# A change to a kernel

A Trainium2 kernel in raw Bass. Each change is traced through the code before it is run; then its result is given, and at the end why.

## The inputs

The reference program's inputs, by name, type and shape:

~~~text
L0_attn_x: float32 [8, 512, 128]
L0_attn_w_qkv: float32 [128, 384]
L0_attn_w_out: float32 [128, 128]
L0_attn_b_out: float32 [128]
L0_ffn_w_gate: float32 [352, 128]
L0_ffn_w_up: float32 [352, 128]
L0_ffn_w_down: float32 [128, 352]
L1_attn_Wq: float32 [128, 128]
L1_attn_bq: float32 [128]
L1_attn_Wk: float32 [128, 128]
L1_attn_bk: float32 [128]
L1_attn_Wv: float32 [128, 128]
L1_attn_bv: float32 [128]
L1_attn_Wo: float32 [128, 128]
L1_attn_bo: float32 [128]
L1_ffn_Wr1: float32 [128, 32]
L1_ffn_br1: float32 [32]
L1_ffn_Wr2: float32 [32, 8]
L1_ffn_br2: float32 [8]
L1_ffn_Ws1: float32 [128, 512]
L1_ffn_bs1: float32 [512]
L1_ffn_Ws2: float32 [512, 128]
L1_ffn_bs2: float32 [128]
L1_ffn_We1: float32 [8, 128, 512]
L1_ffn_be1: float32 [8, 512]
L1_ffn_We2: float32 [8, 512, 128]
L1_ffn_be2: float32 [8, 128]
~~~

## The kernel

This version passes the check below. Parts that the changes do not touch are left out, as marked.

~~~python
import concourse.bass as bass
from concourse import mybir
from concourse.alu_op_type import AluOpType as ALU
from contextlib import ExitStack
FP32 = mybir.dt.float32
BF16 = mybir.dt.bfloat16
I32 = mybir.dt.int32
U32 = mybir.dt.uint32
ACT = mybir.ActivationFunctionType
AX = mybir.AxisListType
P = 128
B, T = 8, 512
NT = T // P
NH, HD = 16, 8
NP = 3
SK = NP * NP * HD
SKM = SK + 2
VW = HD + 1
HG = 4
NG = NH // HG
NB = NG // 2
F0 = 352
FC = [(0, 128), (128, 128), (256, 96)]
QB = 16
NE, FE = 9, 512
EC = FE // P
EPS = 1e-5
SCALE = 1.0 / float(HD) ** 0.5
NRING, NACC, NMX = 2, 2, 2
NEX = 3
NPAIR = NH * NT // 2
SLOTS = NG * NT
LEAD = 3
XT_SLOT, QK_SLOT, HT_SLOT = 6, 8, 12
# ... lines 35 to 39 left out
TWO_ONES = 1.0 + 127 * 2.0 ** -16
def head(g, j):
    return (g // 2 * HG + j) * 2 + g % 2
class Ring:
    def __init__(self, banks, ahead, turn, last):
        self.banks = banks
        self.uses = {"ahead": ahead, "turn": turn, "last": last}
        self.index = {part: {name: n for n, name in enumerate(names)} for part, names in self.uses.items()}
    def count(self, part, bank, until=None):
        n = len(self.uses[part]) if until is None else until
        return len(range(bank, n, self.banks))
    def at(self, part, it, name):
        n = self.index[part][name]
        bank = n % self.banks
        before = self.count(part, bank, n)
        if part != "ahead":
            before = it * self.count("turn", bank) + (self.count("ahead", bank) + before)
        return bank, before
    def start(self, part, it, bank):
        return 0 if part == "ahead" else it * self.count("turn", bank) + self.count("ahead", bank)
def maxima_of_chunk(e, c):
    r = []
    for layer, by_expert, before in ((0, M0_BY_EXPERT, M0_IN_PROJECTION), (1, M1_BY_EXPERT, 0)):
        n, first = by_expert[e], before + sum(by_expert[:e])
        r += [(layer, first + i) for i in range(n * c // EC, n * (c + 1) // EC)]
    return r
def maxima_of_slot(k):
    first = 2 * (M0_IN_PROJECTION + sum(M0_BY_EXPERT))
    left, slots = 2 * NPAIR - first, M0_SLOT - 1
    n = [] if k == 0 or k >= M0_SLOT else range(first + left * (k - 1) // slots, first + left * k // slots)
    return [(i // NT, i % NT) for i in n]
def ring_uses():
    def ffn_up(t):
        return [("gate", t), ("up", t)]
    def attention_out(l, after_sums=(), after_oT=(), after_aT=()):
        return [*after_sums, *[("oT", l, t) for t in range(0, NT, 2)], *after_oT, ("aT", l), *after_aT, ("out", l)]
    def turn(last):
        r = [] if last else ["xT0", "q0", "k0"]
        r += ["hT0", "hT1", "hT2", "down"]
        if last:
            r += attention_out(0) + ["xT1"]
        else:
            r += attention_out(0, ["xqT", "v0"], ffn_up(0), ffn_up(1)) + ffn_up(2) + ffn_up(3) + ["xT1"]
        r += ["v1", "q1", "k1", "r1", ("H", 0, 0), "lg"]
        for e in range(NE):
            if e == 3:
                r += ["wT"]
            for c in range(EC):
                if (e, c) == M1_CHUNK:
                    r += ["m1"]
                if (e, c) != (0, 0):
                    r += [("H", e, c)]
        for k in range(SLOTS):
            if k == M0_SLOT and not last:
                r += ["m0"]
            r += [] if last else [("T", *tile) for tile in maxima_of_slot(k)]
        return r + attention_out(1)
    def lead():
        return [("E", 0, k, i) for k in range(LEAD) for i in range(HG // 2)]
    def pairs(last):
        r = [("E", 0, k, i) for k in range(LEAD, SLOTS) for i in range(HG // 2)]
        r += [] if last else [("M", 0, pair) for pair in range(M0_IN_PROJECTION)]
        for e in range(NE):
            for c in range(EC):
                r += [("M", *m) for m in maxima_of_chunk(e, c) if m[0] == 1 or not last]
        r += [("E", 1, k, i) for k in range(SLOTS) for i in range(HG // 2)]
        return r if last else r + lead()
    ahead = ["xT0", "q0", "k0", "v0", "wg", "wu", "wd", "xqT"]
    for t in range(NT):
        ahead += ffn_up(t)
    ahead += ["m0_low", "m0_high"]
    acc = [("pv", 0, n) for n in range(NB)]
    for e in range(NE):
        acc += (["mb"] if e == 3 else []) + ([("o", e - 1)] if e else [])
    acc += [("o", NE - 1)] + [("pv", 1, n) for n in range(NB)]
    return (Ring(NRING, ahead, turn(False), turn(True)), Ring(NACC, [], acc, acc),
            Ring(NMX, [("M", 0, pair) for pair in range(NPAIR)] + lead(), pairs(False), pairs(True)))
def two_layers(nc, x, w_qkv, w_out0, b_out0, w_gate, w_up, w_down, wqT, wkT, wvT, woT, bq, bk, bv, bo,
               wr1, br1, wr2, br2, w1, b1, w2, b2, scratch, out):
    ring, accs, mxs = ring_uses()
    ctx = ExitStack()
    with ctx:
        def sb(name, shape, dt=FP32):
            return ctx.enter_context(nc.sbuf_tensor(name, shape, dt))
        def sem(name):
            return ctx.enter_context(nc.semaphore(name))
# ... lines 126 to 149 left out
        parts = sb("parts", [P, NP, 2, T], BF16)
        vs = [sb("vs0", [P, NT, NH, 2 * VW]), sb("vs1", [P, NT, NH, 2 * VW])]
        qs = [sb("qs0", [P, NH, T], BF16), sb("qs1", [P, NH, T], BF16)]
        ks = [sb("ks0", [P, NH, T], BF16), sb("ks1", [P, NH, T], BF16)]
        nm = [sb("nm0", [P, NT, NH]), sb("nm1", [P, NT, NH])]
        nm_hl = sb("nm_hl", [NH, 2, T], BF16)
# ... lines 156 to 167 left out
        NQ = T // QB
# ... lines 169 to 176 left out
        rb = [ctx.enter_context(nc.psum_tensor(f"ring{i}", [P, 512], FP32)) for i in range(NRING)]
        acc = [ctx.enter_context(nc.psum_tensor(f"sums{i}", [P, 512], FP32)) for i in range(NACC)]
        mx = [ctx.enter_context(nc.psum_tensor(f"mx{i}", [P, 2, 512], FP32)) for i in range(NMX)]
# ... lines 180 to 183 left out
        mx_free = [sem(f"mx_free{i}") for i in range(NMX)]
# ... lines 185 to 187 left out
        fp4_done, ones_set = sem("fp4_done"), sem("ones_set")
        x_in, x_used = sem("x_in"), sem("x_used")
        var_ready = [sem("var_ready0"), sem("var_ready1")]
        rstd_ready = [sem("rstd_ready0"), sem("rstd_ready1")]
        xn_ready = [sem("xn_ready0"), sem("xn_ready1")]
        res_ready = sem("res_ready")
        qk_split, p3_ready = sem("qk_split"), sem("p3_ready")
        scratch_out = sem("scratch_out")
        stack_in = [sem("stack_in0"), sem("stack_in1")]
        low_stack_in = sem("low_stack_in")
        nm_row_in = [sem("nm_row_in0"), sem("nm_row_in1")]
        low_rows_in = sem("low_rows_in")
        pv_done = sem("pv_done")
        xq_ready, h_ready = sem("xq_ready"), sem("h_ready")
        lgd_ready, le_ready, gd_ready, e2_ready = sem("lgd_ready"), sem("le_ready"), sem("gd_ready"), sem("e2_ready")
        w9_ready = sem("w9_ready")
        mb_done, o_done = sem("mb_done"), sem("o_done")
        macc_free = sem("macc_free")
        N_WEIGHT_DMAS, N_FP4_DMAS, N_STACK = 17, 7, 2 * NP * NP
        def wait(eng, s, value):
            if type(value) is not int or value > 0:
                eng.wait_ge(s, value)
        def nth(l, b):
            if l == 0:
                return b * 2 if type(b) is not int or b > 0 else 1
            return b * 2 + 3 if type(b) is not int else b * 2 + 2
        def read_out(eng, part, it, name):
            bank, before = ring.at(part, it, name)
            eng.wait_ge(ring_free[bank], before + 1)
        def pair_read_out(eng, part, it, name):
            bank, before = mxs.at(part, it, name)
            eng.wait_ge(mx_free[bank], before + 1)
        def sums_read_out(eng, part, it, name):
            bank, before = accs.at(part, it, name)
            eng.wait_ge(acc_free[bank], before + 2)
        def slots_before(l, b):
            return b * (2 * SLOTS) + l * SLOTS
        def ex_buffer(l, k):
            return (2 + k + (1 - l) * SLOTS) % NEX
# ... lines 227 to 229 left out
        def _(sp):
            for dst, src in [(x_sb[:, :, :], None), (wqkv_sb[:, :], w_qkv), (wo_sb[0][:, :], w_out0), (wo_sb[1][:, :], woT),
# ... lines 232 to 239 left out
                if src is None:
                    sp.dma_start(dst, x[0].rearrange("(t p) c -> p t c", p=P)).then_inc(x_in, 16)
                elif src is w_qkv:
                    sp.dma_start(dst, src).then_inc(qkv0_in, 16)
                else:
                    sp.dma_start(dst, src).then_inc(weights_in, 16)
            registers = []
            def fixed(value):
                if type(value) is int:
                    return value
                register = sp.alloc_register(f"fixed{len(registers)}")
                registers.append(register)
                sp.reg_mov(register, value)
                return sp.snap(register)
            def x_values(b):
                return fixed(b), fixed(b * T)
            def load_x(values):
                used, row = values
                sp.wait_ge(x_used, used)
                sp.wait_ge(xn_ready[0], used)
                sp.dma_start(x_sb[:, :, :], x_rows[bass.ds(row, T), :].rearrange("(t p) c -> p t c", p=P)).then_inc(x_in, 16)
            def stack_values(l, b):
                return fixed(nth(l, b)), fixed(nth(l, b) * 16)
            def store_parts(l, values):
                split, stored = values
                sp.wait_ge(qk_split, split)
                sp.wait_ge(p3_ready, split)
                sp.dma_start(scratch[l].rearrange("i m p t -> p i m t"), parts[:, :, :, :]).then_inc(scratch_out, 16)
                sp.wait_ge(scratch_out, stored)
            def load_stacks(l, first, last, done):
                for i in range(NP):
                    for j in range(NP):
                        r, rows = (NP * i + j) * HD, slice(first * HD, last * HD)
                        q_part = scratch[l, i, 0, rows].rearrange("(h d) t -> d h t", d=HD)
                        k_part = scratch[l, j, 1, rows].rearrange("(h d) t -> d h t", d=HD)
                        sp.dma_start(qs[l][r:r + HD, first:last, :], q_part).then_inc(done, 16)
                        sp.dma_start(ks[l][r:r + HD, first:last, :], k_part).then_inc(done, 16)
            def read_out_values(part, it, name):
                bank, before = ring.at(part, it, name)
                return ring_free[bank], fixed(before + 1)
            def load_max_rows(l, values):
                sp.wait_ge(*values)
                for a in range(2):
                    sp.dma_start(qs[l][SK + a:SK + a + 1, :, :], nm_hl[:, a, :]).then_inc(nm_row_in[l], 16)
            def turn(it, part):
                last = part == "last"
                if not last:
                    next_x, stacks0 = x_values(it + 1), stack_values(0, it + 1)
                    rows0 = read_out_values(part, it, "m0")
                    half_done, all_done = fixed(slots_before(0, it) + SLOTS // 2), fixed(slots_before(1, it))
                stacks1, rows1 = stack_values(1, it), read_out_values(part, it, "m1")
                if not last:
                    load_x(next_x)
                    store_parts(0, stacks0)
                    sp.wait_ge(pv_done, half_done)
                    load_stacks(0, 0, NH // 2, low_stack_in)
                    sp.wait_ge(pv_done, all_done)
                    load_stacks(0, NH // 2, NH, stack_in[0])
                store_parts(1, stacks1)
                load_stacks(1, 0, NH, stack_in[1])
                load_max_rows(1, rows1)
                if not last:
                    load_max_rows(0, rows0)
            sp.wait_ge(ones_set, 1)
            store_parts(0, stack_values(0, 0))
            load_stacks(0, 0, NH // 2, low_stack_in)
            load_stacks(0, NH // 2, NH, stack_in[0])
            sp.dma_start(w1_sb[:, :, :], w1).then_inc(weights_in, 16)
            sp.dma_start(w2_sb[:, :, :, :], w2).then_inc(weights_in, 16)
            sp.wait_ge(ones_set, 2)
            for name, first, done in (("m0_low", 0, low_rows_in), ("m0_high", NH // 2, nm_row_in[0])):
                sp.wait_ge(*read_out_values("ahead", 0, name))
                for a in range(2):
                    sp.dma_start(qs[0][SK + a:SK + a + 1, first:first + NH // 2, :], nm_hl[0:NH // 2, a, :]).then_inc(done, 16)
            with sp.Fori(0, B - 1) as it:
                turn(it, "turn")
            turn(B - 1, "last")
        @block.gpsimd
        def _(pool):
            pool.memset(work[:, :], 0.0).then_inc(consts_set, 1)
            pool.memset(ident[:, :], 0.0).then_inc(consts_set, 1)
            pool.dma_start(bo_sb[1][:, :], bo.partition_broadcast(P)).then_inc(macc_free, 16)
            pool.wait_ge(consts_set, 2)
            pool.affine_select(out=ident[:, :], in_=ident[:, :], compare_op=ALU.not_equal, fill=1.0,
                               base=0, pattern=[[-1, P]], channel_multiplier=1).then_inc(consts_set, 1)
            pool.iota(iota8[:, :], pattern=[[1, 8]], base=0, channel_multiplier=0,
                      allow_small_or_imprecise_dtypes=True).then_inc(consts_set, 1)
            pool.memset(minus_half[:, :], -0.5).then_inc(consts_set, 1)
            pool.wait_ge(consts_set, 5)
            def rstd_of(l, b):
                pool.wait_ge(var_ready[l], b + 1)
                pool.tensor_tensor(rstd[:, :], veps[:, :], minus_half[:, :], ALU.pow).then_inc(rstd_ready[l], 1)
            def residual0(b):
                for t in range(NT):
                    last = pool.tensor_tensor(acc0[:, t, :], x_sb[:, t, :], bo_sb[0][:, :], ALU.add)
                last.then_inc(x_used, 1)
            def residual1(b):
                pool.wait_ge(macc_free, b * 16 + 16)
                for t in range(NT):
                    last = pool.tensor_tensor(macc[:, t, :], x1[:, t, :], bo_sb[1][:, :], ALU.add)
                last.then_inc(res_ready, 1)
            def third_part(l, b):
                pool.wait_ge(qk_split, nth(l, b))
                for m in range(2):
                    last = pool.tensor_tensor(parts[:, 2, m, :], qk_f[:, m, :], parts[:, 1, m, :], ALU.subtract)
                last.then_inc(p3_ready, 1)
            def store_out(part, it):
                read_out(pool, part, it, ("out", 1))
                pool.dma_start(out_rows[bass.ds(it * T, T), :].rearrange("(t p) c -> p t c", p=P), macc[:, :, :]).then_inc(macc_free, 16)
            rstd_of(0, 0)
            pool.wait_ge(rstd_ready[0], 1)
            pool.memset(ks[0][64:P, :, :].bitcast(FP32), TWO_ONES).then_inc(ones_set, 1)
            pool.wait_ge(ones_set, 1)
            third_part(0, 0)
            pool.wait_ge(p3_ready, 1)
            pool.memset(ks[1][64:P, :, :].bitcast(FP32), TWO_ONES).then_inc(ones_set, 1)
            pool.wait_ge(ones_set, 2)
            pool.wait_ge(weights_in, 16 * N_WEIGHT_DMAS)
            residual0(0)
            with pool.Fori(0, B - 1) as it:
# ... lines 360 to 369 left out
            store_out("last", B - 1)
            pool.wait_ge(macc_free, 16 * B + 16)
        @block.scalar
        def _(act):
            def from_ring(part, it, name):
                bank, before = ring.at(part, it, name)
                act.wait_ge(ring_full[bank], before + 1)
                return rb[bank], ring_free[bank]
            def copy_out(part, it, name, dst, rows=P, width=T):
                bank, free = from_ring(part, it, name)
                act.copy(dst, bank[0:rows, 0:width]).then_inc(free, 1)
            def values0(part, it):
                bank, free = from_ring(part, it, "v0")
                if part != "ahead":
                    act.wait_ge(pv_done, slots_before(1, it))
                act.copy(vs[0][:, :, :, VW:VW + HD].rearrange("p t h d -> p (t h) d"),
                         bank[:, :].rearrange("p (n d) -> p n d", d=HD)).then_inc(free, 1)
            def gates(part, it, t):
                bank, free = from_ring(part, it, ("gate", t))
                if t >= 2:
                    read_out(act, part, it, ("up", t - 2))
                act.activation(sg[:, t % 2, :], bank[:, 0:F0], ACT.Silu).then_inc(free, 1)
# ... lines 392 to 399 left out
            def ffn_hidden(part, it, chunks):
                for c in chunks:
                    n = FC[c][1]
                    copy_out(part, it, f"hT{c}", hqT[0:n, c, :], rows=n)
            def buffer_free(l, b, k):
                if type(b) is not int or slots_before(l, b) + k >= NEX:
                    act.wait_ge(pv_done, slots_before(l, b) + (k - (NEX - 1)))
# ... lines 407 to 415 left out
            def turn(it, part):
                last = part == "last"
                for k in range(LEAD, SLOTS):
                    if k == XT_SLOT + 1 and not last:
                        copy_out(part, it, "xT0", xnT[0][:, :])
                    if k == QK_SLOT + 1 and not last:
                        qk_out(0, part, it, it + 1)
                    if k == HT_SLOT + 1:
                        ffn_hidden(part, it, (0, 1))
                    if k == HT_SLOT + 3:
                        ffn_hidden(part, it, (2,))
                    exponentials(0, part, it, it, k)
                if last:
                    copy_out(part, it, ("aT", 0), attT[:, :])
                    copy_out(part, it, "xT1", xnT[1][:, :])
                else:
                    copy_out(part, it, "xqT", xqT[:, :])
                    values0(part, it)
                    gates(part, it, 0)
                    copy_out(part, it, ("aT", 0), attT[:, :])
                    gates(part, it, 1)
                    gates(part, it, 2)
                    gates(part, it, 3)
                    copy_out(part, it, "xT1", xnT[1][:, :])
                qk_out(1, part, it, it)
                bank, free = from_ring(part, it, "r1")
                act.activation(r1_sb[:, :], bank[0:32, :], ACT.Relu, bias=br1_sb[:, 0:1]).then_inc(free, 1)
                for e in range(NE):
                    if e == 0:
                        act.wait_ge(pv_done, slots_before(1, it))
                    if e == 3:
                        copy_out(part, it, "wT", w9T[:, :], rows=NE)
                    if e >= 2:
                        act.wait_ge(o_done, it * NE + (e - 1))
                    for c in range(EC):
                        bank, free = from_ring(part, it, ("H", e, c))
                        act.activation(ex[:, e % 2, c, :], bank[:, :], ACT.Silu, bias=b1_sb[:, e * EC + c:e * EC + c + 1]).then_inc(free, 1)
                    if e == 0:
                        act.wait_ge(lgd_ready, it + 1)
                        act.activation(le[:, :, :], le[:, :, :], ACT.Exp).then_inc(le_ready, 1)
                    if e == 1:
                        act.wait_ge(gd_ready, it + 1)
                        act.activation(e2[:, :], e2[:, :], ACT.Tanh, scale=0.25).then_inc(e2_ready, 1)
                for k in range(SLOTS):
                    exponentials(1, part, it, it, k)
                if not last:
                    exponentials(0, part, it, it + 1, 0)
                    exponentials(0, part, it, it + 1, 1)
                copy_out(part, it, ("aT", 1), attT[:, :])
                if not last:
                    exponentials(0, part, it, it + 1, 2)
# ... lines 467 to 489 left out
        def _(dve):
            def from_ring(part, it, name):
                bank, before = ring.at(part, it, name)
                dve.wait_ge(ring_full[bank], before + 1)
                return rb[bank], ring_free[bank]
# ... lines 495 to 505 left out
            def norm_apply(l, b):
                src = x_sb if l == 0 else x1
                dve.wait_ge(rstd_ready[l], b + 1)
                for t in range(NT):
                    last = dve.tensor_scalar(xn[l][:, t, :], src[:, t, :], mv[:, t, 0:1], rstd[:, t:t + 1], ALU.subtract, ALU.mult)
                last.then_inc(xn_ready[l], 1)
            def split_qk(l, part, it, b):
                wait(dve, scratch_out, (nth(l, b) - 1) * 16)
                read_out(dve, part, it, f"k{l}")
                dve.tensor_copy(parts[:, 0, :, :], qk_f[:, :, :])
                dve.drain()
                dve.tensor_tensor(qk_f[:, :, :], qk_f[:, :, :], parts[:, 0, :, :], ALU.subtract)
                dve.drain()
                dve.tensor_copy(parts[:, 1, :, :], qk_f[:, :, :]).then_inc(qk_split, 1)
            def values1(part, it):
                bank, free = from_ring(part, it, "v1")
                dve.tensor_tensor(vs[1][:, :, :, VW:VW + HD], bank[:, :].rearrange("p (t h d) -> p t h d", t=NT, d=HD),
                                  bv_sb[:, :].rearrange("p (h d) -> p h d", d=HD).unsqueeze(1).broadcast_to([P, NT, NH, HD]),
                                  ALU.add).then_inc(free, 1)
            def quantize(dst, src, n):
                nb = n // QB
                s3, d3 = src.rearrange("p (k q) -> p k q", q=QB), dst.rearrange("p (k q) -> p k q", q=QB)
                e2d = binade[:, 0:n]
                def each(a):
                    return a[:, 0:nb].unsqueeze(2).broadcast_to([P, nb, QB])
# ... lines 531 to 549 left out
            def quantize_x(b):
                dve.drain()
                quantize(xq[:, :, :].rearrange("p t c -> p (t c)"), xn[0][:, :, :].rearrange("p t c -> p (t c)"), T).then_inc(xq_ready, 1)
            def ffn_up(part, it, t):
                read_out(dve, part, it, ("gate", t))
                bank, free = from_ring(part, it, ("up", t))
                dve.tensor_tensor(h_sb[:, t, :], sg[:, t % 2, :], bank[:, 0:F0], ALU.mult).then_inc(free, 1)
            def ffn_down(part, it, b):
                bank, free = from_ring(part, it, "down")
                dve.wait_ge(x_used, b + 1)
                a = acc0[:, :, :].rearrange("p t c -> p (t c)")
                dve.tensor_tensor(a, a, bank[:, :], ALU.add).then_inc(free, 1)
            def maxima(l, part, it, pair):
                h, t = pair // (NT // 2), pair % (NT // 2) * 2
                bank, before = mxs.at(part, it, ("M", l, pair))
                dve.wait_ge(mx_full[bank], before + 1)
                dve.tensor_reduce(nm[l][:, t:t + 2, h], mx[bank][:, :, :], AX.X, ALU.max, negate=True).then_inc(mx_free[bank], 1)
            def tile_maxima(part, it, h, t):
                bank, free = from_ring(part, it, ("T", h, t))
                dve.tensor_reduce(nm[0][:, t:t + 1, h], bank[:, :], AX.X, ALU.max, negate=True).then_inc(free, 1)
            def max_rows(l, part, it, b):
                if l == 1:
                    dve.wait_ge(nm_row_in[0], b * 32 + 32)
                else:
                    wait(dve, nm_row_in[1], b * 32)
                split_rows(part, it, f"m{l}", NH)
            def split_rows(part, it, name, rows):
                bank, free = from_ring(part, it, name)
                dve.tensor_copy(nm_hl[0:rows, 0, :], bank[0:rows, :])
                dve.drain()
                dve.tensor_tensor(nm_hl[0:rows, 1, :], bank[0:rows, :], nm_hl[0:rows, 0, :], ALU.subtract).then_inc(free, 1)
            def sums_out(l, part, it, n):
                dve.wait_ge(pv_done, slots_before(l, it) + (n + 1) * (2 * NT))
                bank = accs.at(part, it, ("pv", l, n))[0]
                dve.tensor_copy(pv_sb[:, n, :], acc[bank][:, :]).then_inc(acc_free[bank], 1)
            def attention_out(l, part, it):
                for t in range(0, NT, 2):
# ... lines 587 to 591 left out
                    dve.tensor_tensor(att[:, t:t + 2, :].rearrange("p t (i q d) -> p (t i) q d", q=2, d=HD), heads[:, :, :, 0:HD],
                                      r.unsqueeze(3).broadcast_to([P, NH, 2, HD]), ALU.mult).then_inc(free, 1)
            def add_projection(l, part, it):
                bank, free = from_ring(part, it, ("out", l))
                res, dst = (acc0, x1) if l == 0 else (macc, macc)
                dve.tensor_tensor(dst[:, :, :].rearrange("p t c -> p (t c)"), res[:, :, :].rearrange("p t c -> p (t c)"),
                                  bank[:, :], ALU.add).then_inc(free, 1)
# ... lines 599 to 642 left out
                def hidden(t):
                    quantize(h_sb[:, t, :], h_sb[:, t, :], F0).then_inc(h_ready, 1)
# ... lines 645 to 710 left out
            def quantize_weights(n):
                start, width = n * 3 * P, min(3 * P, 6 * P + F0 - n * 3 * P)
                quantize(work[:, start:start + width], work[:, start:start + width], width).then_inc(fp4_done, 1)
# ... lines 714 to 722 left out
            norm_apply(0, 0)
            dve.wait_ge(fp4_in, 16 * N_FP4_DMAS)
            dve.wait_ge(consts_set, 5)
            quantize_weights(0)
# ... lines 727 to 736 left out
                if pair == NPAIR // 2 + 2:
                    split_rows("ahead", 0, "m0_low", NH // 2)
                maxima(0, "ahead", 0, pair)
            dve.wait_ge(low_rows_in, 32)
            split_rows("ahead", 0, "m0_high", NH // 2)
            dve.wait_ge(weights_in, 16 * N_WEIGHT_DMAS)
            with dve.Fori(0, B - 1) as it:
                turn("turn", it)
            turn("last", B - 1)
        @block.tensor
        def _(pe):
            def to_ring(part, it, name):
                bank, before = ring.at(part, it, name)
                wait(pe, ring_free[bank], before)
                return rb[bank], ring_full[bank]
            def transpose_tiles(part, it, name, src, cols=P):
                bank, full = to_ring(part, it, name)
                for t in range(NT):
                    last = pe.transpose(bank[0:cols, t * P:(t + 1) * P], src(t), ident[:, :])
                last.then_inc(full, 1)
            def product(part, it, name, lhsT, rhs, rows=P, width=T):
                bank, full = to_ring(part, it, name)
                pe.matmul(bank[0:rows, 0:width], lhsT, rhs, start=True, stop=True).then_inc(full, 1)
            def token_product(part, it, name, src, w, width=P):
                bank, full = to_ring(part, it, name)
                for t in range(NT):
                    last = pe.matmul(bank[:, t * width:(t + 1) * width], src[:, t * P:(t + 1) * P], w, start=True, stop=True)
                last.then_inc(full, 1)
            def norm0(part, it, b):
                pe.wait_ge(xn_ready[0], b + 1)
                transpose_tiles(part, it, "xT0", lambda t: xn[0][:, t, :])
            def qk0(part, it):
                read_out(pe, part, it, "xT0")
                product(part, it, "q0", wqkv_sb[:, 0:P], xnT[0][:, :])
                product(part, it, "k0", wqkv_sb[:, P:2 * P], xnT[0][:, :])
            def v0(part, it):
                token_product(part, it, "v0", xnT[0], wqkv_sb[:, 2 * P:3 * P])
            def quantized_x(part, it, b):
                pe.wait_ge(xq_ready, b + 1)
                transpose_tiles(part, it, "xqT", lambda t: xq[:, t, :])
            def gate(part, it, t):
                if t == 0:
                    read_out(pe, part, it, "xqT")
                product(part, it, ("gate", t), xqT[:, t * P:(t + 1) * P], wgT[:, :], width=F0)
            def up(part, it, t):
                product(part, it, ("up", t), xqT[:, t * P:(t + 1) * P], wuT[:, :], width=F0)
            def ffn_up(part, it, t):
                gate(part, it, t)
                up(part, it, t)
            def ffn_hidden(part, it, chunks):
                pe.wait_ge(h_ready, it * NT + NT)
                for c in chunks:
                    f, n = FC[c]
                    transpose_tiles(part, it, f"hT{c}", lambda t: h_sb[:, t, f:f + n], cols=n)
            def ffn_down(part, it, b):
                read_out(pe, part, it, "hT2")
                bank, full = to_ring(part, it, "down")
                for t in range(NT):
                    for c, (f, n) in enumerate(FC):
                        last = pe.matmul(bank[:, t * P:(t + 1) * P], hqT[0:n, c, t * P:(t + 1) * P], wdT[0:n, c, :],
                                         start=c == 0, stop=c == len(FC) - 1)
                last.then_inc(full, 1)
            def to_pair(part, it, name):
                bank, before = mxs.at(part, it, name)
                wait(pe, mx_free[bank], before)
                return mx[bank], mx_full[bank]
            def maxima(l, part, it, b, pair):
                h, t0 = pair // (NT // 2), pair % (NT // 2) * 2
                if pair == 0:
                    pe.wait_ge(stack_in[1] if l else low_stack_in, (b + 1) * (16 * N_STACK))
                if pair == NPAIR // 2 and l == 0:
                    pe.wait_ge(stack_in[0], (b + 1) * (16 * N_STACK))
                bank, full = to_pair(part, it, ("M", l, pair))
                for i in range(2):
                    last = pe.matmul(bank[:, i, :], qs[l][0:SK, h, (t0 + i) * P:(t0 + i + 1) * P],
                                     ks[l][0:SK, h, :], start=True, stop=True)
                last.then_inc(full, 1)
            def tile_maxima(part, it, h, t):
                bank, full = to_ring(part, it, ("T", h, t))
                pe.matmul(bank[:, :], qs[0][0:SK, h, t * P:(t + 1) * P], ks[0][0:SK, h, :],
                          start=True, stop=True).then_inc(full, 1)
            def max_rows(l, part, it):
                if l == 0:
                    for t in (NT - 2, NT - 1):
                        read_out(pe, part, it, ("T", NH - 1, t))
                else:
                    for pair in (NPAIR - 2, NPAIR - 1):
                        pair_read_out(pe, part, it, ("M", l, pair))
                transpose_tiles(part, it, f"m{l}", lambda t: nm[l][:, t, :], cols=NH)
            def first_max_rows(name, first, last_pair):
                for pair in (last_pair - 1, last_pair):
                    pair_read_out(pe, "ahead", 0, ("M", 0, pair))
                transpose_tiles("ahead", 0, name, lambda t: nm[0][:, t, first:first + NH // 2], cols=NH // 2)
            def to_sums(part, it, name):
                bank, before = accs.at(part, it, name)
                pe.wait_ge(acc_free[bank], before + 1)
            def weighted_sums(l, part, it, k):
                g, s = k // NT, k % NT
                n, q = g // 2, g % 2
                if q == 0 and s == 0:
                    to_sums(part, it, ("pv", l, n))
                bank = accs.at(part, it, ("pv", l, n))[0]
                if l == 1 or k >= LEAD:
                    pair_read_out(pe, part, it, ("E", l, k, HG // 2 - 1))
                else:
                    pe.wait_ge(mx_free[NMX - 1], mxs.start(part, it, NMX - 1) + (k + 1 - LEAD))
                values = vs[l][:, :, :, :].rearrange("p t h c -> p (t h c)")
                for j in range(HG):
                    start = (s * NH + head(g, j)) * (2 * VW) + (1 - q) * VW
                    last = pe.matmul(acc[bank][32 * j:32 * j + 2 * VW, :], values[:, start:start + 2 * VW], ex[:, ex_buffer(l, k), j, :],
                                     start=q == 0 and s == 0, stop=q == 1 and s == NT - 1, tile_position=(0, 32 * j))
                last.then_inc(pv_done, 1)
            def scores(l, bank, k, j):
                h, s = head(k // NT, j), k % NT
                return pe.matmul(bank, ks[l][0:SKM, h, s * P:(s + 1) * P], qs[l][0:SKM, h, :], start=True, stop=True)
            def score_pair(l, part, it, k, i):
                bank, full = to_pair(part, it, ("E", l, k, i))
                scores(l, bank[:, 0, :], k, 2 * i)
                scores(l, bank[:, 1, :], k, 2 * i + 1).then_inc(full, 1)
            def slot_scores(l, part, it, k):
                for i in range(HG // 2):
                    score_pair(l, part, it, k, i)
            def attention_out(l, part, it, after_sums=(), after_oT=(), after_aT=()):
# ... lines 860 to 863 left out
                for t in range(0, NT, 2):
                    bank, full = to_ring(part, it, ("oT", l, t))
                    for i in range(2 * NB):
                        last = pe.transpose(bank[:, i * P:(i + 1) * P], pv_sb[:, i % NB, (t + i // NB) * P:(t + i // NB + 1) * P], ident[:, :])
                    last.then_inc(full, 1)
                for step in after_oT:
                    step()
# ... lines 871 to 876 left out
            def output_biases(part, it):
                read_out(pe, part, it, "wT")
                to_sums(part, it, "mb")
                bank = accs.at(part, it, "mb")[0]
                for t in range(NT):
                    last = pe.matmul(acc[bank][:, t * P:(t + 1) * P], w9T[:, t * P:(t + 1) * P], b2_sb[:, :], start=True, stop=True)
                last.then_inc(mb_done, 1)
            def expert_hidden(part, it, e, c):
                product(part, it, ("H", e, c), w1_sb[:, e, c * P:(c + 1) * P], xnT[1][:, :])
            def expert_out(part, it, e, t):
                if t == 0:
                    to_sums(part, it, ("o", e))
                    read_out(pe, part, it, ("H", e, EC - 1))
                bank = accs.at(part, it, ("o", e))[0]
                for c in range(EC):
                    last = pe.matmul(acc[bank][:, t * P:(t + 1) * P], ex[:, e % 2, c, t * P:(t + 1) * P], w2_sb[:, e, c, :],
                                     start=c == 0, stop=c == EC - 1)
                if t == NT - 1:
                    last.then_inc(o_done, 1)
            def turn(part, it):
# ... lines 897 to 899 left out
                for k in range(LEAD, SLOTS):
# ... lines 901 to 906 left out
                    if k == HT_SLOT + 2:
                        ffn_hidden(part, it, (2,))
                    if k == SLOTS // 2:
                        pe.wait_ge(nm_row_in[0], it * 32 + 32)
                    slot_scores(0, part, it, k)
                    weighted_sums(0, part, it, k - 1)
                ffn_down(part, it, it)
# ... lines 914 to 953 left out
                            expert_out(part, it, e - 1, c)
                for t in range(NT // 2):
                    expert_out(part, it, NE - 1, t)
                pe.wait_ge(nm_row_in[1], it * 32 + 32)
                slot_scores(1, part, it, 0)
                for t in range(NT // 2, NT):
                    expert_out(part, it, NE - 1, t)
# ... lines 961 to 968 left out
                    if k >= 1:
                        weighted_sums(1, part, it, k - 1)
                if not last_turn:
                    pe.wait_ge(nm_row_in[0], it * 32 + 64)
                    slot_scores(0, part, it, 0)
                weighted_sums(1, part, it, SLOTS - 1)
                if last_turn:
# ... lines 976 to 986 left out
            for n, (name, a) in enumerate((("wg", 0), ("wu", 3))):
                pe.wait_ge(fp4_done, n + 1)
                bank, full = to_ring("ahead", 0, name)
                for c, (f, n) in enumerate(FC):
                    last = pe.transpose(bank[:, f:f + n], work[0:n, (a + c) * P:(a + c + 1) * P], ident[0:n, 0:n])
                last.then_inc(full, 1)
            pe.wait_ge(fp4_done, 3)
            bank, full = to_ring("ahead", 0, "wd")
            for c, (f, n) in enumerate(FC):
                last = pe.transpose(bank[0:n, c * P:(c + 1) * P], work[:, 6 * P + f:6 * P + f + n], ident[:, :])
            last.then_inc(full, 1)
            quantized_x("ahead", 0, 0)
            for pair in range(2):
# ... lines 1000 to 1006 left out
                    first_max_rows("m0_low", 0, NPAIR // 2 - 1)
                maxima(0, "ahead", 0, 0, pair)
            first_max_rows("m0_high", NH // 2, NPAIR - 1)
            pe.wait_ge(low_rows_in, 32)
            for k in range(LEAD):
                slot_scores(0, "ahead", 0, k)
            pe.wait_ge(weights_in, 16 * N_WEIGHT_DMAS)
            with pe.Fori(0, B - 1) as it:
                turn("turn", it)
            turn("last", B - 1)
def kernel(**inputs):
# ... lines 1018 to 1020 left out
    def a(name):
        return np.asarray(inputs[name])
# ... lines 1023 to 1034 left out
    arrays = {name: np.ascontiguousarray(v) for name, v in arrays.items()}
    nc = bacc.Bacc("TRN2", target_bir_lowering=False, num_devices=1)
    args = {name: nc.dram_tensor(name, v.shape, FP32, kind="ExternalInput").ap() for name, v in arrays.items()}
    scratch = nc.dram_tensor("scratch", (2, NP, 2, P, T), BF16, kind="Internal").ap()
    out = nc.dram_tensor("out", (B, T, P), FP32, kind="ExternalOutput").ap()
    two_layers(nc, **args, scratch=scratch, out=out)
    r = run_bass_kernel_spmd(nc, [arrays], core_ids=[0])
    return r.results[0]["out"]
~~~

## The check

Each version is built for the chip and then run in the instruction-level simulator with its race detector on. The run must end, and the outputs must be finite and agree with the reference within bounds. A version can fail by a data race, a semaphore race, a deadlock, NaN or inf, wrong values, a read of memory that it has not written, or a refusal by the build. The simulator fills memory that was never written with NaN and refuses most reads of bytes that still belong to an earlier tile.

## Change 1, to the kernel above

~~~diff
--- before.py
+++ after.py
@@ -13,8 +13,8 @@
 NT = T // P
 NH, HD = 16, 8
 NP = 3
-SK = NP * NP * HD
-SKM = SK + 2
+NQK = NP * NP - 1
+HALF = NQK * HD
 VW = HD + 1
 HG = 4
 NG = NH // HG
@@ -40,6 +40,14 @@
 TWO_ONES = 1.0 + 127 * 2.0 ** -16
 def head(g, j):
     return (g // 2 * HG + j) * 2 + g % 2
+def main_rows(u):
+    return slice(u * HALF, u * HALF + HALF)
+def rest_rows(u):
+    return slice(HALF - HD, HALF) if u else slice(HALF, HALF + HD)
+def max_row(u, a):
+    return HALF - HD - 2 + a if u else HALF + HD + a
+def score_rows(u):
+    return slice(0, P) if u else slice(0, HALF + HD + 2)
 class Ring:
     def __init__(self, banks, ahead, turn, last):
         self.banks = banks
@@ -67,7 +75,7 @@
     first = 2 * (M0_IN_PROJECTION + sum(M0_BY_EXPERT))
     left, slots = 2 * NPAIR - first, M0_SLOT - 1
     n = [] if k == 0 or k >= M0_SLOT else range(first + left * (k - 1) // slots, first + left * k // slots)
-    return [(i // NT, i % NT) for i in n]
+    return [(i // (2 * NT) * 2 + i % 2, i // 2 % NT) for i in n]
 def ring_uses():
     def ffn_up(t):
         return [("gate", t), ("up", t)]
@@ -115,7 +123,7 @@
     return (Ring(NRING, ahead, turn(False), turn(True)), Ring(NACC, [], acc, acc),
             Ring(NMX, [("M", 0, pair) for pair in range(NPAIR)] + lead(), pairs(False), pairs(True)))
 def two_layers(nc, x, w_qkv, w_out0, b_out0, w_gate, w_up, w_down, wqT, wkT, wvT, woT, bq, bk, bv, bo,
-               wr1, br1, wr2, br2, w1, b1, w2, b2, scratch, out):
+               wr1, br1, wr2, br2, w1, b1, w2, b2, scratch, rest, out):
     ring, accs, mxs = ring_uses()
     ctx = ExitStack()
     with ctx:
@@ -194,6 +202,7 @@
         qk_split, p3_ready = sem("qk_split"), sem("p3_ready")
         scratch_out = sem("scratch_out")
         stack_in = [sem("stack_in0"), sem("stack_in1")]
+        rest_in = [sem("rest_in0"), sem("rest_in1")]
         low_stack_in = sem("low_stack_in")
         nm_row_in = [sem("nm_row_in0"), sem("nm_row_in1")]
         low_rows_in = sem("low_rows_in")
@@ -203,7 +212,7 @@
         w9_ready = sem("w9_ready")
         mb_done, o_done = sem("mb_done"), sem("o_done")
         macc_free = sem("macc_free")
-        N_WEIGHT_DMAS, N_FP4_DMAS, N_STACK = 17, 7, 2 * NP * NP
+        N_WEIGHT_DMAS, N_FP4_DMAS, N_STORES, N_STACK, N_ROWS = 17, 7, 16 * 8, 16 * 4, 16 * 4
         def wait(eng, s, value):
             if type(value) is not int or value > 0:
                 eng.wait_ge(s, value)
@@ -259,28 +268,41 @@
                 sp.wait_ge(xn_ready[0], used)
                 sp.dma_start(x_sb[:, :, :], x_rows[bass.ds(row, T), :].rearrange("(t p) c -> p t c", p=P)).then_inc(x_in, 16)
             def stack_values(l, b):
-                return fixed(nth(l, b)), fixed(nth(l, b) * 16)
+                return fixed(nth(l, b)), fixed(nth(l, b) * N_STORES)
             def store_parts(l, values):
                 split, stored = values
                 sp.wait_ge(qk_split, split)
                 sp.wait_ge(p3_ready, split)
-                sp.dma_start(scratch[l].rearrange("i m p t -> p i m t"), parts[:, :, :, :]).then_inc(scratch_out, 16)
+                by_row = scratch[l].rearrange("m h (d n) t -> m (h d) n t", n=NQK)
+                last_row = rest[l].rearrange("m h d t -> m (h d) t")
+                for i in range(NP):
+                    n = slice(NP * i, min(NP * i + NP, NQK))
+                    width = n.stop - n.start
+                    sp.dma_start(by_row[0, :, n, :], parts[:, i:i + 1, 0, :].broadcast_to([P, width, T])).then_inc(scratch_out, 16)
+                    sp.dma_start(by_row[1, :, n, :], parts[:, 0:width, 1, :]).then_inc(scratch_out, 16)
+                for m in range(2):
+                    sp.dma_start(last_row[m], parts[:, NP - 1, m, :]).then_inc(scratch_out, 16)
                 sp.wait_ge(scratch_out, stored)
             def load_stacks(l, first, last, done):
-                for i in range(NP):
-                    for j in range(NP):
-                        r, rows = (NP * i + j) * HD, slice(first * HD, last * HD)
-                        q_part = scratch[l, i, 0, rows].rearrange("(h d) t -> d h t", d=HD)
-                        k_part = scratch[l, j, 1, rows].rearrange("(h d) t -> d h t", d=HD)
-                        sp.dma_start(qs[l][r:r + HD, first:last, :], q_part).then_inc(done, 16)
-                        sp.dma_start(ks[l][r:r + HD, first:last, :], k_part).then_inc(done, 16)
+                for m, dst in ((1, ks[l]), (0, qs[l])):
+                    for u in range(2):
+                        heads = slice(first + u, last, 2)
+                        sp.dma_start(dst[main_rows(u), heads, :], scratch[l, m, heads].rearrange("h r t -> r h t")).then_inc(done, 16)
+                for m, dst in ((1, ks[l]), (0, qs[l])):
+                    for u in range(2):
+                        heads = slice(first + u, last, 2)
+                        sp.dma_start(dst[rest_rows(u), heads, :], rest[l, m, heads].rearrange("h d t -> d h t")).then_inc(rest_in[l], 16)
             def read_out_values(part, it, name):
                 bank, before = ring.at(part, it, name)
                 return ring_free[bank], fixed(before + 1)
             def load_max_rows(l, values):
                 sp.wait_ge(*values)
+                max_rows_of(l, 0, NH, nm_row_in[l])
+            def max_rows_of(l, first, last, done):
                 for a in range(2):
-                    sp.dma_start(qs[l][SK + a:SK + a + 1, :, :], nm_hl[:, a, :]).then_inc(nm_row_in[l], 16)
+                    for u in range(2):
+                        r = max_row(u, a)
+                        sp.dma_start(qs[l][r:r + 1, first + u:last:2, :], nm_hl[u:last - first:2, a, :]).then_inc(done, 16)
             def turn(it, part):
                 last = part == "last"
                 if not last:
@@ -300,17 +322,16 @@
                 load_max_rows(1, rows1)
                 if not last:
                     load_max_rows(0, rows0)
-            sp.wait_ge(ones_set, 1)
+            sp.wait_ge(ones_set, 4)
             store_parts(0, stack_values(0, 0))
             load_stacks(0, 0, NH // 2, low_stack_in)
             load_stacks(0, NH // 2, NH, stack_in[0])
             sp.dma_start(w1_sb[:, :, :], w1).then_inc(weights_in, 16)
             sp.dma_start(w2_sb[:, :, :, :], w2).then_inc(weights_in, 16)
-            sp.wait_ge(ones_set, 2)
+            sp.wait_ge(ones_set, 8)
             for name, first, done in (("m0_low", 0, low_rows_in), ("m0_high", NH // 2, nm_row_in[0])):
                 sp.wait_ge(*read_out_values("ahead", 0, name))
-                for a in range(2):
-                    sp.dma_start(qs[0][SK + a:SK + a + 1, first:first + NH // 2, :], nm_hl[0:NH // 2, a, :]).then_inc(done, 16)
+                max_rows_of(0, first, first + NH // 2, done)
             with sp.Fori(0, B - 1) as it:
                 turn(it, "turn")
             turn(B - 1, "last")
@@ -346,14 +367,17 @@
             def store_out(part, it):
                 read_out(pool, part, it, ("out", 1))
                 pool.dma_start(out_rows[bass.ds(it * T, T), :].rearrange("(t p) c -> p t c", p=P), macc[:, :, :]).then_inc(macc_free, 16)
+            def set_ones(l):
+                for n, (rows, first, value) in enumerate([(qs[l][0:HALF], 1, 0.0), (ks[l][0:32], 1, 0.0),
+                                                          (ks[l][32:HALF], 1, TWO_ONES), (ks[l][HALF:HALF + 32], 0, TWO_ONES)]):
+                    pool.memset(rows[:, first:NH:2, :].bitcast(FP32), value).then_inc(ones_set, 1)
+                    pool.wait_ge(ones_set, l * 4 + n + 1)
             rstd_of(0, 0)
             pool.wait_ge(rstd_ready[0], 1)
-            pool.memset(ks[0][64:P, :, :].bitcast(FP32), TWO_ONES).then_inc(ones_set, 1)
-            pool.wait_ge(ones_set, 1)
+            set_ones(0)
             third_part(0, 0)
             pool.wait_ge(p3_ready, 1)
-            pool.memset(ks[1][64:P, :, :].bitcast(FP32), TWO_ONES).then_inc(ones_set, 1)
-            pool.wait_ge(ones_set, 2)
+            set_ones(1)
             pool.wait_ge(weights_in, 16 * N_WEIGHT_DMAS)
             residual0(0)
             with pool.Fori(0, B - 1) as it:
@@ -510,7 +534,7 @@
                     last = dve.tensor_scalar(xn[l][:, t, :], src[:, t, :], mv[:, t, 0:1], rstd[:, t:t + 1], ALU.subtract, ALU.mult)
                 last.then_inc(xn_ready[l], 1)
             def split_qk(l, part, it, b):
-                wait(dve, scratch_out, (nth(l, b) - 1) * 16)
+                wait(dve, scratch_out, (nth(l, b) - 1) * N_STORES)
                 read_out(dve, part, it, f"k{l}")
                 dve.tensor_copy(parts[:, 0, :, :], qk_f[:, :, :])
                 dve.drain()
@@ -560,18 +584,18 @@
                 a = acc0[:, :, :].rearrange("p t c -> p (t c)")
                 dve.tensor_tensor(a, a, bank[:, :], ALU.add).then_inc(free, 1)
             def maxima(l, part, it, pair):
-                h, t = pair // (NT // 2), pair % (NT // 2) * 2
+                h, t = pair // NT * 2, pair % NT
                 bank, before = mxs.at(part, it, ("M", l, pair))
                 dve.wait_ge(mx_full[bank], before + 1)
-                dve.tensor_reduce(nm[l][:, t:t + 2, h], mx[bank][:, :, :], AX.X, ALU.max, negate=True).then_inc(mx_free[bank], 1)
+                dve.tensor_reduce(nm[l][:, t, h:h + 2], mx[bank][:, :, :], AX.X, ALU.max, negate=True).then_inc(mx_free[bank], 1)
             def tile_maxima(part, it, h, t):
                 bank, free = from_ring(part, it, ("T", h, t))
-                dve.tensor_reduce(nm[0][:, t:t + 1, h], bank[:, :], AX.X, ALU.max, negate=True).then_inc(free, 1)
+                dve.tensor_reduce(nm[0][:, t, h:h + 1], bank[:, :], AX.X, ALU.max, negate=True).then_inc(free, 1)
             def max_rows(l, part, it, b):
                 if l == 1:
-                    dve.wait_ge(nm_row_in[0], b * 32 + 32)
+                    dve.wait_ge(nm_row_in[0], b * N_ROWS + N_ROWS)
                 else:
-                    wait(dve, nm_row_in[1], b * 32)
+                    wait(dve, nm_row_in[1], b * N_ROWS)
                 split_rows(part, it, f"m{l}", NH)
             def split_rows(part, it, name, rows):
                 bank, free = from_ring(part, it, name)
@@ -737,7 +761,7 @@
                 if pair == NPAIR // 2 + 2:
                     split_rows("ahead", 0, "m0_low", NH // 2)
                 maxima(0, "ahead", 0, pair)
-            dve.wait_ge(low_rows_in, 32)
+            dve.wait_ge(low_rows_in, N_ROWS)
             split_rows("ahead", 0, "m0_high", NH // 2)
             dve.wait_ge(weights_in, 16 * N_WEIGHT_DMAS)
             with dve.Fori(0, B - 1) as it:
@@ -801,20 +825,20 @@
                 wait(pe, mx_free[bank], before)
                 return mx[bank], mx_full[bank]
             def maxima(l, part, it, b, pair):
-                h, t0 = pair // (NT // 2), pair % (NT // 2) * 2
+                hp, t = pair // NT, pair % NT
                 if pair == 0:
-                    pe.wait_ge(stack_in[1] if l else low_stack_in, (b + 1) * (16 * N_STACK))
+                    pe.wait_ge(stack_in[1] if l else low_stack_in, (b + 1) * N_STACK)
                 if pair == NPAIR // 2 and l == 0:
-                    pe.wait_ge(stack_in[0], (b + 1) * (16 * N_STACK))
+                    pe.wait_ge(stack_in[0], (b + 1) * N_STACK)
                 bank, full = to_pair(part, it, ("M", l, pair))
-                for i in range(2):
-                    last = pe.matmul(bank[:, i, :], qs[l][0:SK, h, (t0 + i) * P:(t0 + i + 1) * P],
-                                     ks[l][0:SK, h, :], start=True, stop=True)
-                last.then_inc(full, 1)
+                products(l, bank[:, 0, :], 2 * hp, t)
+                products(l, bank[:, 1, :], 2 * hp + 1, t).then_inc(full, 1)
+            def products(l, bank, h, t):
+                r = main_rows(h % 2)
+                return pe.matmul(bank, qs[l][r, h, t * P:(t + 1) * P], ks[l][r, h, :], start=True, stop=True)
             def tile_maxima(part, it, h, t):
                 bank, full = to_ring(part, it, ("T", h, t))
-                pe.matmul(bank[:, :], qs[0][0:SK, h, t * P:(t + 1) * P], ks[0][0:SK, h, :],
-                          start=True, stop=True).then_inc(full, 1)
+                products(0, bank[:, :], h, t).then_inc(full, 1)
             def max_rows(l, part, it):
                 if l == 0:
                     for t in (NT - 2, NT - 1):
@@ -848,7 +872,8 @@
                 last.then_inc(pv_done, 1)
             def scores(l, bank, k, j):
                 h, s = head(k // NT, j), k % NT
-                return pe.matmul(bank, ks[l][0:SKM, h, s * P:(s + 1) * P], qs[l][0:SKM, h, :], start=True, stop=True)
+                r = score_rows(h % 2)
+                return pe.matmul(bank, ks[l][r, h, s * P:(s + 1) * P], qs[l][r, h, :], start=True, stop=True)
             def score_pair(l, part, it, k, i):
                 bank, full = to_pair(part, it, ("E", l, k, i))
                 scores(l, bank[:, 0, :], k, 2 * i)
@@ -907,7 +932,7 @@
                     if k == HT_SLOT + 2:
                         ffn_hidden(part, it, (2,))
                     if k == SLOTS // 2:
-                        pe.wait_ge(nm_row_in[0], it * 32 + 32)
+                        pe.wait_ge(nm_row_in[0], it * N_ROWS + N_ROWS)
                     slot_scores(0, part, it, k)
                     weighted_sums(0, part, it, k - 1)
                 ffn_down(part, it, it)
@@ -954,7 +979,8 @@
                             expert_out(part, it, e - 1, c)
                 for t in range(NT // 2):
                     expert_out(part, it, NE - 1, t)
-                pe.wait_ge(nm_row_in[1], it * 32 + 32)
+                pe.wait_ge(rest_in[1], (it + 1) * N_STACK)
+                pe.wait_ge(nm_row_in[1], it * N_ROWS + N_ROWS)
                 slot_scores(1, part, it, 0)
                 for t in range(NT // 2, NT):
                     expert_out(part, it, NE - 1, t)
@@ -969,7 +995,8 @@
                     if k >= 1:
                         weighted_sums(1, part, it, k - 1)
                 if not last_turn:
-                    pe.wait_ge(nm_row_in[0], it * 32 + 64)
+                    pe.wait_ge(rest_in[0], (it + 2) * (2 * N_STACK))
+                    pe.wait_ge(nm_row_in[0], it * N_ROWS + 2 * N_ROWS)
                     slot_scores(0, part, it, 0)
                 weighted_sums(1, part, it, SLOTS - 1)
                 if last_turn:
@@ -1007,7 +1034,8 @@
                     first_max_rows("m0_low", 0, NPAIR // 2 - 1)
                 maxima(0, "ahead", 0, 0, pair)
             first_max_rows("m0_high", NH // 2, NPAIR - 1)
-            pe.wait_ge(low_rows_in, 32)
+            pe.wait_ge(rest_in[0], 2 * N_STACK)
+            pe.wait_ge(low_rows_in, N_ROWS)
             for k in range(LEAD):
                 slot_scores(0, "ahead", 0, k)
             pe.wait_ge(weights_in, 16 * N_WEIGHT_DMAS)
@@ -1035,8 +1063,9 @@
     arrays = {name: np.ascontiguousarray(v) for name, v in arrays.items()}
     nc = bacc.Bacc("TRN2", target_bir_lowering=False, num_devices=1)
     args = {name: nc.dram_tensor(name, v.shape, FP32, kind="ExternalInput").ap() for name, v in arrays.items()}
-    scratch = nc.dram_tensor("scratch", (2, NP, 2, P, T), BF16, kind="Internal").ap()
+    scratch = nc.dram_tensor("scratch", (2, 2, NH, HALF, T), BF16, kind="Internal").ap()
+    rest = nc.dram_tensor("rest", (2, 2, NH, HD, T), BF16, kind="Internal").ap()
     out = nc.dram_tensor("out", (B, T, P), FP32, kind="ExternalOutput").ap()
-    two_layers(nc, **args, scratch=scratch, out=out)
+    two_layers(nc, **args, scratch=scratch, rest=rest, out=out)
     r = run_bass_kernel_spmd(nc, [arrays], core_ids=[0])
     return r.results[0]["out"]
~~~

### Trace

1. Hunks in order.
- Constants: `SK`, `SKM` go; `NQK` = 8, `HALF` = 64.
- Row helpers: `main_rows` 0:64 / 64:128, `rest_rows` 64:72 / 56:64, `max_row` 72,73 / 54,55, `score_rows` 0:74 / 0:128 (even / odd heads).
- `maxima_of_slot`: new (h, t) order of the "T" names.
- New DRAM `rest`, semaphores `rest_in`; `N_STORES` = 128, `N_STACK` = 64, `N_ROWS` = 64.
- SP: 8 stores, 4 + 4 stack loads, 4 max-row DMAs from `nm_hl[u:last - first:2, a, :]`; `ones_set` waits 4, 8.
- Pool: `set_ones`, four memsets per layer.
- DVE: `scratch_out` count, `nm` indices, row waits.
- PE: `products` on 64-row halves into `mx` and ring banks, `scores` rows, `rest_in` waits.
- Host: shapes of `scratch`, `rest`.

2. Stores. `by_row` row (h d), slot n is scratch row d·8+n of head h; h steps 64·T = 8·(8·T), so (h d) merges. i=0: n 0:3; i=1: n 3:6; i=2: n 6:8, width 2. q gets part i repeated, k gets parts 0..width-1. That gives pairs (0,0..2), (1,0..2), (2,0..1); `rest` holds (2,2). All 8 slots are written and no destination repeats; the Trainium skill page "DMA: Bandwidth & Descriptors" allows a source to repeat. 6+2 DMAs × 16 = 128 = `N_STORES`. For l=0, b=0: `nth` = 1, SP waits 128. `split_qk(1, b=0)`: `nth` = 2, DVE waits 128, after all eight reads of `parts`. Each batch is waited in full before the next is issued, so values are unambiguous.

3. Stack loads. first=0, last=8, u=1: heads 1,3,5,7 into rows 64:128; `rest` into 56:64. `done` gets 4×16 = 64 per call, PE waits `(b + 1) * N_STACK`. `rest_in[0]` gets two calls per batch, 128. Ahead: wait 128. Turn 0: `(it + 2) * (2 * N_STACK)` = 256; turn 6: 1024 = 8 batches. `rest_in[1]`: 64 per turn, last wait 512. Can a later batch fill a count early? The next layer-0 loads follow `sp.wait_ge(pv_done, half_done)` of the following turn, which PE reaches only after the wait. The next layer-1 loads follow `qk_split` of the next turn. No mixing arises.

4. Never-written rows? Odd heads read 0:128. qs odd: memset 0:64 to zero, max rows 54,55, rest 56:64, main 64:128. ks odd: 0:32 zero, 32:64 ones, rest 56:64, main 64:128. Rows 32:54 give 0×1, rows 54,55 give -max×1. Even heads read 0:74: qs main 0:64, rest 64:72, max 72,73; ks ones at 64:96 with 64:72 overwritten by rest. Every row read has a writer. The zero rows are never overwritten later.

5. Memset against DMA. `set_ones(0)` ends at `ones_set` = 4, and `sp.wait_ge(ones_set, 4)` precedes layer-0 loads. Layer 1 ends at 8, waited before the turns. Each memset is followed by its own wait, so the counts are sequential. PE sees the memsets through SP's wait and the DMA semaphores. The memsets start at partitions 0, 0, 32, 64 with 64, 32, 32, 32 partitions; the bitcast is over 512 contiguous bf16, giving 256 fp32.

6. Max rows. `nm_hl[u:last - first:2, a, :]` steps the partition in dim 0, which is the dim the DGE takes partitions from; the one-row-step rule for dim 0 is stated for compute engines. m0_high: first=8, last=16, u=1: source partitions 1,3,5,7 hold heads 9..15 odd (transposed from `nm[0][:, t, 8:16]`), destination `9:16:2`. 4×16 = 64. `nm_row_in[0]`: ahead 64, turn 0 128 = `it * N_ROWS + 2 * N_ROWS`. DVE `max_rows(1, b=0)` waits 64. Do these writes collide with `products`? Even heads read 0:64 and get 72,73; odd heads read 64:128 and get 54,55. The rows are disjoint per head.

7. Index agreement. PE pair 5: hp=1, t=1, heads 2,3. DVE: h = 5//4·2 = 2, t=1, `nm[:, 1, 2:4]`. Pair 16 is hp=4, head 8, where `stack_in[0]` is waited. Pair 15 ends heads 6,7, matching `NPAIR // 2 - 1`. `maxima_of_slot`: `first` = 2·pairs done; i=2p+u gives h = p//4·2+u, t = p%4, continuing the pair order. i=63 gives (15,3), i=61 gives (15,2), i=62 gives (14,3).

8. Does `max_rows(0)` still wait for all reductions? It reads out ("T",15,2) and ("T",15,3), i=61 and 63. Consecutive uses alternate two banks, so both names sit on one bank. The i=62 tile, (14,3), is on the other bank. Then `transpose_tiles` calls `to_ring(part, it, "m0")`, which waits `ring_free[bank] >= before`. In `ring_uses`, "m0" is appended at k = M0_SLOT, and `maxima_of_slot` gives tiles only for k < M0_SLOT, so "m0" directly follows i=63. It therefore takes the bank of i=62, and `wait(pe, ring_free[bank], before)` counts the read-out of i=62, whose reduce carries `.then_inc(free, 1)`. The write of `nm[0][:, 3, 14]` is ordered before the transposes. The names exist provided at least three tiles remain; the constants are in left-out lines 35 to 39.

9. Row tiles. The two `products` of a pair use rows 0:64 and 64:128, different row groups. The Trainium skill page "PSUM — Partial Sum Buffer" forbids different row tiles in one bank at once. `mx` is [P, 2, 512] fp32, so `bank[:, 0, :]` and `bank[:, 1, :]` are separate 2 KiB banks. Successive pairs and ring tiles on the same bank are separated by the free wait. The single increment on the second matmul: the Trainium skill page "TensorE: Matmul & The Clock Gate" states that matmuls complete in program order, also across tiles. Both operands start at partition 64, a legal tile row, with 64 rows; no `tile_position` is passed, and how the builder derives it is not printed.

10. Overwriting while scores read. Slots 0..7 use groups 0,1: `head(0,j)` = 0,2,4,6, `head(1,j)` = 1,3,5,7. Rest loads for heads 0..7 follow `half_done`, those for 8..15 follow `all_done`, in the same call as the main loads. Layer-1 rest loads sit behind `store_parts(1, ...)` like the main loads, with the scores of the previous turn earlier in the `qk_split` chain (partly in left-out `turn`).

11. Ahead scores, slots 0..2, even heads 0..6: they follow `rest_in[0]` ≥ 128 and `low_rows_in` ≥ 64. Odd low heads come in slot 4, later on PE. High heads wait `nm_row_in[0]` at k=8. Deadlock: SP issues all rest loads before waiting on anything from PE's later work, so the new waits are reachable.

12. Values. The maximum now omits the (2,2) product, a term near 2^-32 relative; the shift cancels in the normalisation. Scores keep all nine products. Leftover `SK` or `32` literals: the diff covers the file, and left-out parts (exponentials, turn) are not judged.

13. Weighing. No certain fault is found; counts, rows and indices agree. The riskiest new access is the transpose of `nm[0]` against the (14,3) reduction, closed by `wait(pe, ring_free[bank], before)` in `to_ring`. Next is the pair of concurrent row-tile matmuls, closed by the two-bank shape of `mx`. Residual risk lies in the build's handling of the partition-stepped DMA source and the partition-64 operands. The forecast is a pass.

Verdict before the run: it passes the check (chance of passing: 72 in 100).

### Result

The version passed the check. It also gave the right result on a Trainium2 chip.

## Why change 1 passed

A near version failed with a data race:

~~~text
RaceCondition: Serialization hazard (Pool instruction with Q7 core 2 writing SBUF partitions 32-47 then Pool instruction with Q7 core 0 writing SBUF partitions 32-47): the earlier instruction is Pool instruction #13 and engine Pool is only synchronized with Pool instructions through #11 when the current instruction issues; two Q7 cores both reading, or both writing, the same 16 SBUF partitions at the same time can corrupt data and hang the Pool engine (seen on trn2 hardware). Make the Pool engine wait for the earlier instruction's completion before it issues the current one.
Earlier instruction:
[cut]
~~~

From that version to this one:

~~~diff
--- before.py
+++ after.py
@@ -369,11 +369,13 @@
                 pool.dma_start(out_rows[bass.ds(it * T, T), :].rearrange("(t p) c -> p t c", p=P), macc[:, :, :]).then_inc(macc_free, 16)
             def set_ones(l):
-                pool.memset(qs[l][0:HALF, 1:NH:2, :].bitcast(FP32), 0.0).then_inc(ones_set, 1)
-                pool.memset(ks[l][0:32, 1:NH:2, :].bitcast(FP32), 0.0).then_inc(ones_set, 1)
-                pool.memset(ks[l][32:HALF, 1:NH:2, :].bitcast(FP32), TWO_ONES).then_inc(ones_set, 1)
-                pool.memset(ks[l][HALF:HALF + 32, 0:NH:2, :].bitcast(FP32), TWO_ONES).then_inc(ones_set, 1)
+                for n, (rows, first, value) in enumerate([(qs[l][0:HALF], 1, 0.0), (ks[l][0:32], 1, 0.0),
+                                                          (ks[l][32:HALF], 1, TWO_ONES), (ks[l][HALF:HALF + 32], 0, TWO_ONES)]):
+                    pool.memset(rows[:, first:NH:2, :].bitcast(FP32), value).then_inc(ones_set, 1)
+                    pool.wait_ge(ones_set, l * 4 + n + 1)
             rstd_of(0, 0)
+            pool.wait_ge(rstd_ready[0], 1)
             set_ones(0)
             third_part(0, 0)
+            pool.wait_ge(p3_ready, 1)
             set_ones(1)
             pool.wait_ge(weights_in, 16 * N_WEIGHT_DMAS)
~~~

The place where the change could most easily have broken is `set_ones` on the Pool engine. It issues four memsets in a row that start at partitions 0, 0, 32 and 64. In a Pool compute instruction the Q7 cores are counted from the operand's start partition. So `qs[l][0:HALF]` writes partitions 32-47 with core 2, and `ks[l][32:HALF]` writes them with core 0. The rule comes from the message: two Q7 cores both reading, or both writing, the same 16 partitions at once can corrupt data and hang Pool, whatever tensors the bytes belong to. The Trainium skill page "GPSIMD Engine Reference" states that consecutive Pool instructions form no barrier between the cores.

The near version issued the four memsets with no wait between them. Its message names core 2 and then core 0 on partitions 32-47, with Pool synchronized only through #11 while #13 was earlier. The later instruction is the third memset, the only printed Pool instruction that reaches partitions 32-47 with core 0. The text of the earlier one is cut: it is the first memset, #13, since the wait on `consts_set` covers Pool's instructions through the memset of `minus_half` (#11) and the `rstd_of` instruction is #12; the near version also lacked `pool.wait_ge(rstd_ready[0], 1)` and `pool.wait_ge(p3_ready, 1)`. The added waits close this case and the one with the `rstd_of` instruction. In this version `pool.wait_ge(ones_set, l * 4 + n + 1)` follows each memset: values 1 to 4, then 5 to 8. Each memset completes before the next Pool instruction issues. The kernel before the change had the same guard, `pool.wait_ge(ones_set, 1)` after its memset that starts at partition 64.

The trace in hindsight. The forecast was right, but the trace never saw the Q7-core hazard in `set_ones`, the fault of the near version. Step 5 quoted the closing fact, "Each memset is followed by its own wait", and read it as bookkeeping of counts; step 13 ranked other accesses as riskiest. Step 2 is false in one count: layer 1 of batch 0 runs inside `Fori`, where `b` is not an int, so `nth(1, b)` is `b * 2 + 3` = 3 and `split_qk` waits for 256, after the layer-0 stores of batch 1, not for 128. The other counts, 128, 64, 256, 1024, 512 and the indices of step 7, recount. Step 8 rested on left-out constants for the tile count, step 10 partly on left-out `turn`. The build and the chip run settle the open doubts: the partition-stepped DMA source `nm_hl[u:last - first:2, a, :]` and the partition-64 matmul operands were accepted and gave right values.

To carry over. When a change adds back-to-back Pool compute instructions whose operands start at different partitions, count the Q7 cores from each start partition.
